# A change to a kernel

A Trainium2 kernel in Tile for eight cores. Each change is traced through the code before it is run; then its result is given, and at the end why.

## The reference

~~~python
import numpy as np
import jax
import jax.numpy as jnp
def _softmax(x, axis=-1):
    return jax.nn.softmax(x, axis=axis)
def _gelu(x):
    return jax.nn.gelu(x, approximate=True)
def _silu(x):
    return jax.nn.silu(x)
def _sigmoid(x):
    return jax.nn.sigmoid(x)
def _layernorm(x, axis=-1, eps=1e-05):
    m = jnp.mean(x, axis=axis, keepdims=True)
    v = jnp.var(x, axis=axis, keepdims=True)
    return (x - m) / jnp.sqrt(v + eps)
def _scatter_add(tgt, idx, src, axis=0):
    return tgt.at[idx].add(src)
def _segment_sum(src, seg, n):
    return jax.ops.segment_sum(src, seg, n)
kernel_name = 'mk_macaron_d1_jaxref_r4_3e321f'
def setup_float32(seed: int=0):
    np.random.seed(seed)
    _w = jnp.asarray
    def _L0_attn_setup():
        import jax, jax.numpy as jnp
        import numpy as np
        D_MODEL = 256
        N_HEADS = 16
        K_TOP = 64
        D_HEAD = D_MODEL // N_HEADS
        key = jax.random.key(0)
        ks = jax.random.split(key, 9)
        B, L = (8, 1024)
        bound = 1.0 / np.sqrt(D_MODEL)
        lin = lambda k: jax.random.uniform(k, (D_MODEL, D_MODEL), jnp.float32, -bound, bound)
        vec = lambda k: jax.random.uniform(k, (D_MODEL,), jnp.float32, -bound, bound)
        return {'query': jax.random.normal(ks[0], (B, L, D_MODEL), jnp.float32), 'Wq': lin(ks[1]), 'bq': vec(ks[2]), 'Wk': lin(ks[3]), 'bk': vec(ks[4]), 'Wv': lin(ks[5]), 'bv': vec(ks[6]), 'Wo': lin(ks[7]), 'bo': vec(ks[8])}
    _L0_attn_in = _L0_attn_setup()
    def _L0_ffn_setup():
        import jax, jax.numpy as jnp
        import numpy as np
        B, S, H, E = (2, 2048, 256, 8)
        SCALE = 0.5
        key = jax.random.key(0)
        k1, k2 = jax.random.split(key)
        x = jax.random.normal(k1, (B, S, H), dtype=jnp.float32)
        gate_w = jax.random.normal(k2, (E, H), dtype=jnp.float32) * 0.02
        coeff = SCALE * (1.0 + 0.05 * jnp.arange(E, dtype=jnp.float32))
        expert_w = coeff[:, None, None] * jnp.eye(H, dtype=jnp.float32)
        return {'x': x, 'gate_w': gate_w, 'expert_w': expert_w}
    _L0_ffn_in = _L0_ffn_setup()
    _d = {'L0_attn_query': _L0_attn_in['query'], 'L0_attn_Wq': _L0_attn_in['Wq'], 'L0_attn_bq': _L0_attn_in['bq'], 'L0_attn_Wk': _L0_attn_in['Wk'], 'L0_attn_bk': _L0_attn_in['bk'], 'L0_attn_Wv': _L0_attn_in['Wv'], 'L0_attn_bv': _L0_attn_in['bv'], 'L0_attn_Wo': _L0_attn_in['Wo'], 'L0_attn_bo': _L0_attn_in['bo'], 'L0_ffn_gate_w': _L0_ffn_in['gate_w'], 'L0_ffn_expert_w': _L0_ffn_in['expert_w']}
    _x0 = _d['L0_attn_query']
    _d['L0_attn_query'] = jax.random.normal(jax.random.fold_in(jax.random.key(0), 1), (16, 1024, 256), dtype=_x0.dtype)
    del _x0
    return _d
def reference_float32(L0_attn_query, L0_attn_Wq, L0_attn_bq, L0_attn_Wk, L0_attn_bk, L0_attn_Wv, L0_attn_bv, L0_attn_Wo, L0_attn_bo, L0_ffn_gate_w, L0_ffn_expert_w):
    def _L0_attn_ref(query, Wq, bq, Wk, bk, Wv, bv, Wo, bo):
        import jax, jax.numpy as jnp
        import numpy as np
        D_MODEL = 256
        N_HEADS = 16
        K_TOP = 64
        D_HEAD = D_MODEL // N_HEADS
        B, L_q, D = query.shape
        L_k = L_q
        F_q = L_q // 2 + 1
        F_k = L_k // 2 + 1
        k_top = min(K_TOP, F_q)
        def proj(x, W, b):
            return (x @ W + b).reshape(B, -1, N_HEADS, D_HEAD).transpose(0, 2, 1, 3)
        q = proj(query, Wq, bq)
        k = proj(query, Wk, bk)
        v = proj(query, Wv, bv)
        q_freq = jnp.fft.rfft(q, axis=2)
        k_freq = jnp.fft.rfft(k, axis=2)
        v_freq = jnp.fft.rfft(v, axis=2)
        q_energy = jnp.abs(q_freq).mean(axis=-1)
        _, idx = jax.lax.top_k(q_energy, k_top)
        mapped_idx = jnp.clip(jnp.round(idx.astype(jnp.float32) * (F_k - 1) / (F_q - 1)).astype(jnp.int32), 0, F_k - 1)
        gather = lambda x, i: jnp.take_along_axis(x, i[..., None], axis=2)
        q_top = gather(q_freq, idx)
        k_top_freq = gather(k_freq, mapped_idx)
        v_top = gather(v_freq, mapped_idx)
        eps = 1e-08
        attn_score = (q_top.real * k_top_freq.real).sum(-1) / (D_HEAD ** 0.5 + eps)
        attn = jax.nn.softmax(attn_score, axis=-1)[..., None]
        q_mean_freq = q_freq.mean(axis=2, keepdims=True)
        out_freq = jnp.broadcast_to(q_mean_freq, (B, N_HEADS, F_q, D_HEAD))
        src = (attn * v_top.real).astype(out_freq.dtype)
        bi = jnp.arange(B)[:, None, None]
        hi = jnp.arange(N_HEADS)[None, :, None]
        out_freq = out_freq.at[bi, hi, idx].set(src)
        out_time = jnp.fft.irfft(out_freq, n=L_q, axis=2)
        out = out_time.transpose(0, 2, 1, 3).reshape(B, L_q, D)
        return out @ Wo + bo
    def _L0_ffn_ref(x, gate_w, expert_w):
        import jax, jax.numpy as jnp
        import numpy as np
        B, S, H, E = (2, 2048, 256, 8)
        SCALE = 0.5
        scores = jnp.einsum('bsh,eh->bse', x, gate_w)
        chosen = jnp.argmax(scores, axis=-1)
        onehot = jax.nn.one_hot(chosen, gate_w.shape[0], dtype=x.dtype)
        expert_out = jnp.einsum('bsh,efh->bsef', x, expert_w)
        return x + jnp.einsum('bsef,bse->bsf', expert_out, onehot)
    x = L0_attn_query
    x = x + 0.5 * _L0_ffn_ref(_layernorm(x, axis=-1), L0_ffn_gate_w, L0_ffn_expert_w)
    x = x + _L0_attn_ref(_layernorm(x, axis=-1), L0_attn_Wq, L0_attn_bq, L0_attn_Wk, L0_attn_bk, L0_attn_Wv, L0_attn_bv, L0_attn_Wo, L0_attn_bo)
    x = x + 0.5 * _L0_ffn_ref(_layernorm(x, axis=-1), L0_ffn_gate_w, L0_ffn_expert_w)
    return x
_drawn_inputs = setup_float32
def setup_float32(seed=0):
    import zlib
    import numpy as np
    out = dict(_drawn_inputs(seed))
    spreads = {}
    factors = {'L0_attn_Wq': 5.775,
     'L0_attn_bq': 7.62,
     'L0_attn_Wk': 8.0,
     'L0_attn_bk': 8.0,
     'L0_attn_Wv': 8.0,
     'L0_attn_bv': 7.388,
     'L0_attn_Wo': 4.629,
     'L0_attn_bo': 2.874}
    for name, (base, spread) in spreads.items():
        noise = np.random.default_rng([zlib.crc32(name.encode()), seed]).standard_normal(out[name].shape)
        drawn = base * np.exp(spread * noise) if base else spread * noise
        out[name] = jnp.asarray(drawn.astype(out[name].dtype))
    for name, factor in factors.items():
        out[name] = (out[name] * factor).astype(out[name].dtype)
    return out
def setup_inputs():
    return {k: jnp.asarray(v).astype(jnp.bfloat16) for k, v in setup_float32(0).items()}
def reference(**inputs):
    out = reference_float32(**{k: v.astype(jnp.float32) for k, v in inputs.items()})
    return jax.tree.map(lambda v: v.astype(jnp.bfloat16), out)
~~~

## The kernel

This version passes the check below. Parts that the changes do not touch are left out, as marked.

~~~python
import numpy as np
import concourse.bass as bass
import concourse.tile as tile
from concourse import mybir
from concourse.libnrt import (
    PhysicalAddress,
    get_dma_mask_from_physical,
    logical_to_physical_core_id,
)
F32 = mybir.dt.float32
F16 = mybir.dt.float16
BF16 = mybir.dt.bfloat16
ALU = mybir.AluOpType
ACTF = mybir.ActivationFunctionType
AX = mybir.AxisListType
P = 128
L = 1024
D = 256
E = 8
NS = 8
NF = 258
TOPK = 64
QS = 1.0 / 256.0
BIG = 1.0e30
LO_IDX = [0, 1, 4, 5, 8, 9, 12, 13, 16]
def input_shard_spec():
    return {"L0_attn_query": (("core_a", "core_b", "hbm"), None, None)}
def _tokens():
    p = np.arange(P)
    tok = np.zeros((NS, P), np.int64)
    for j in range(4):
        tok[j] = 4 * p + j
        tok[4 + j] = 512 + 4 * p + j
    return tok
def _constants():
    tok = _tokens()
# ... lines 37 to 66 left out
    iv = np.zeros((P, 8, 4 * P))
# ... lines 68 to 80 left out
    iv = np.concatenate([iv.reshape(P, -1), ivx.reshape(P, -1)], axis=1)
    fwl = fw[:, LO_IDX] - fw[:, LO_IDX].astype(np.float16).astype(np.float64)
    gs = np.zeros((P, 2, 2, 64))
    ex = np.zeros((P, 2, 2, P))
    for m in range(2):
        for par in range(2):
            for c in range(P):
                r = par * 32 + 8 * m + c // 16
                gs[c, m, par, r] = 1.0
                ex[r, m, par, c] = 1.0
    ident = np.eye(P)
    flip = ident[::-1]
    flip0 = np.zeros((P, P))
    for p in range(P):
        flip0[(P - p) % P, p] = 1.0
    small = np.concatenate([ident, flip, flip0, gs.reshape(P, -1), ex.reshape(P, -1)], axis=1)
    fwc = np.concatenate([fw.reshape(P, -1), fwl.reshape(P, -1)], axis=1)
    sw = np.zeros((64, 132))
    for r in range(32):
        sw[32 + r, 128 + r // 8] = 1.0
    for r in range(64):
        sw[r, (r + 32) % 64] = 1.0
        sw[r, 64 + r] = 1.0
        sw[r, 64 + (r + 32) % 64] = 1.0
    rs = np.zeros((32, E + 4 * P))
    for r in range(32):
        rs[r, r % E] = 1.0
        rs[r, E + (r // E) * P:E + (r // E + 1) * P] = 1.0
    return rs.astype(np.float16), fwc.astype(np.float16), small.astype(np.float16), iv.astype(np.float16), sw.astype(np.float32)
def kernel(tc: tile.TileContext, ins: dict, outs: list) -> None:
    nc = tc.nc
    x = ins["L0_attn_query"]
    out = outs[0]
    rs_np, fw_np, small_np, iv_np, sw_np = _constants()
    fw_d = nc.inline_tensor(fw_np, name="c_fw")
    rs_d = nc.inline_tensor(rs_np, name="c_rs")
    small_d = nc.inline_tensor(small_np, name="c_small")
    iv_d = nc.inline_tensor(iv_np, name="c_iv")
    sw_d = nc.inline_tensor(sw_np, name="c_sw")
    NSM = small_np.shape[1]
    from contextlib import ExitStack
    with ExitStack() as es:
        ec = es.enter_context
        cp = ec(tc.tile_pool(name="consts", bufs=1))
        dp = ec(tc.tile_pool(name="dram", bufs=2, space=bass.MemoryType.DRAM))
        wk = ec(tc.tile_pool(name="work", bufs=2))
        w1 = ec(tc.tile_pool(name="work1", bufs=1))
        sm = ec(tc.tile_pool(name="small", bufs=3))
        pT = ec(tc.tile_pool(name="pT", bufs=1, space=bass.MemoryType.PSUM))
        pF = ec(tc.tile_pool(name="pF", bufs=2, space=bass.MemoryType.PSUM))
        pA = ec(tc.tile_pool(name="pA", bufs=2, space=bass.MemoryType.PSUM))
        pS = ec(tc.tile_pool(name="pS", bufs=1, space=bass.MemoryType.PSUM))
        small = cp.tile([P, NSM], F16, name="smallc")
        C0 = 3 * P
        C1 = C0 + 256 + 512
        C2 = 17 * NF
        fwt = w1.tile([P, 26 * NF], F16, tag="fwb", name="fwt")
        ident = small[:, 0:P]
        flip = small[:, P:2 * P]
        flip0 = small[:, 2 * P:C0]
        gs = small[:, C0:C0 + 256].rearrange("p (m q r) -> p m q r", m=2, q=2)
        ex = small[:, C0 + 256:C1].rearrange("p (m q r) -> p m q r", m=2, q=2)
        fw = fwt[:, 0:C2].rearrange("p (a f) -> p a f", f=NF)
        fwl = fwt[:, C2:26 * NF].rearrange("p (a f) -> p a f", f=NF)
        xin, xraw = [], []
        for b in range(2):
            xin.append(wk.tile([P, NS, D], BF16, tag="xa", bufs=4, name=f"xin{b}"))
            xraw.append(cp.tile([P, 4, D], BF16, name=f"xraw{b}"))
        def load_x(b):
            nc.sync.dma_start(out=xin[b][:, 0:4, :], in_=x[b, 0:512, :].rearrange("(p i) c -> p i c", i=4))
            nc.scalar.dma_start(out=xraw[b][:], in_=x[b, 512:1024, :].rearrange("(p i) c -> p i c", i=4))
        gw = cp.tile([E, D], BF16, name="gw")
        nc.sync.dma_start(out=gw[:], in_=ins["L0_ffn_gate_w"][:, :])
        nc.scalar.dma_start(out=small[:, 0:C0], in_=small_d[:, 0:C0])
        load_x(0)
        rsel = cp.tile([32, E + 4 * P], F16, name="rsel")
        nc.sync.dma_start(out=rsel[:], in_=rs_d[:, :])
        wld = w1.tile([P, E, 2, D], BF16, tag="xn", name="wld")
        sw = cp.tile([64, 132], F32, name="sw")
        nc.sync.dma_start(out=sw[:], in_=sw_d[:, :])
        for q in range(2):
            nc.sync.dma_start(out=wld[:, q * 4:q * 4 + 4], in_=ins["L0_ffn_expert_w"][q * 4:q * 4 + 4, :, :].rearrange("e (t p) h -> p e t h", p=P))
        load_x(1)
        wq = {}
        for nm in ("q", "k", "v", "o"):
            wq[nm] = cp.tile([P, 2, D], BF16, name=f"w{nm}")
        brow = cp.tile([P, 4, D], BF16, name="brow")
        ivt = w1.tile([P, 34 * P], F16, tag="ivb", name="iv")
        iv = ivt[:, 0:32 * P].rearrange("p (c n) -> p c n", c=8)
        ivx = ivt[:, 32 * P:34 * P].rearrange("p (c n) -> p c n", c=2)
        nc.gpsimd.memset(brow[:], 0.0)
        def late_loads(md):
            nc.sync.dma_start(out=fwt[:, 0:C2], in_=fw_d[:, 0:C2])
            nc.sync.dma_start(out=fwt[:, C2:26 * NF], in_=fw_d[:, C2:26 * NF])
            for nm in ("q", "k", "v", "o"):
                nc.sync.dma_start(out=wq[nm][:], in_=ins[f"L0_attn_W{nm}"][:, :].rearrange("(k p) c -> p k c", p=P))
            for i, nm in enumerate(("q", "k", "v", "o")):
                nc.sync.dma_start(out=brow[0:1, i, :], in_=ins[f"L0_attn_b{nm}"][:].rearrange("(a c) -> a c", a=1))
            nc.sync.dma_start(out=small[:, C0:C1], in_=small_d[:, C0:C1])
            nc.sync.dma_start(out=ivt[:], in_=iv_d[:, :])
        epst = cp.tile([P, 4], F32, name="epst")
        nc.gpsimd.memset(epst[:], -0.5)
        ewt = cp.tile([P, E], F32, name="ewt")
        for e in range(E):
            nc.gpsimd.memset(ewt[:, e:e + 1], float(E - e))
        sel = cp.tile([P, 72], BF16, name="sel")
        nc.gpsimd.memset(sel[:], 0.0)
        nc.gpsimd.memset(sel[:, 39:71].rearrange("p (s e) -> p s e", e=E)[:, :, 0:1], 1.0)
        ohTs = []
        for i in range(4):
            t = cp.tile([P, P], F16, name=f"ohT{i}")
            nc.gpsimd.memset(t[64:P, :], 0.0)
            ohTs.append(t)
        sblk = cp.tile([P, 4, D], F16, name="sblk")
        nc.gpsimd.memset(sblk[64:P], 0.0)
        bpat = cp.tile([P, 2, 2], BF16, name="bpat")
        nc.gpsimd.memset(bpat[:], 0.0)
        nc.gpsimd.memset(bpat[0:1, 0, 0:1], 1024.0)
        bm = cp.tile([P, 2], F16, name="bm")
        nc.gpsimd.memset(bm[:], 0.0)
        nc.gpsimd.memset(bm[0:1, 0:1], 1024.0 / 513.0)
        opat = cp.tile([P, P], BF16, name="opat")
        nc.gpsimd.memset(opat[:], 0.0)
        nc.gpsimd.memset(opat[0:1, 0:1], 1024.0)
        identb = cp.tile([P, P], BF16, name="identb")
        nc.vector.tensor_copy(identb[:], ident)
        gmean = cp.tile([E, 1], F32, name="gmean")
        nc.vector.tensor_reduce(gmean[:], gw[:], axis=AX.X, op=ALU.add)
        nc.vector.tensor_scalar_mul(gmean[:], gmean[:], -1.0 / D)
        gc = w1.tile([E, D], F32, tag="en", bufs=2, name="gc")
        nc.vector.tensor_scalar(gc[:], gw[:], gmean[:], None, ALU.add)
        gh = w1.tile([E, 2, D], BF16, tag="sc", bufs=2, name="gh")
        nc.vector.tensor_copy(gh[:, 0, :], gc[:])
        nc.vector.tensor_tensor(gh[:, 1, :], gc[:], gh[:, 0, :], ALU.subtract)
        G1 = E + 1
        gt = cp.tile([P, 2, 2, G1], BF16, name="gt")
        nc.gpsimd.memset(gt[:, :, 0, E:G1], 1.0 / D)
        nc.gpsimd.memset(gt[:, :, 1, E:G1], 0.0)
        ptg = pT.tile([P, 2, 2, E], BF16, tag="pt")
# ... lines 220 to 223 left out
        wt = cp.tile([P, 2, E, D], BF16, name="wt")
        def prep_w():
            for e2 in range(E // 2):
                pt = pA.tile([P, 2, 2, 512], BF16, tag="pa")
# ... lines 228 to 238 left out
        def prep_w2():
            pws = pS.tile([64, D], F32, tag="ps")
            for e in range(E):
                for k in range(2):
                    nc.tensor.matmul(pws[:], lhsT=sel[:, 7 - e:71 - e], rhs=wt[:, k, e, :],
                                     start=(e == 0 and k == 0), stop=(e == E - 1 and k == 1))
            for s in range(4):
                nc.vector.tensor_scalar(sblk[0:64, s, :], pws[:], sw[:, 128 + s:129 + s], -1.0, ALU.mult, ALU.mult)
        def stats(src, hh):
            sl = slice(hh * 4, hh * 4 + 4)
            st = sm.tile([P, 4, 6], F32, tag="bnst", bufs=6)
            mv = sm.tile([P, 4, 2], F32, tag="bnmv", bufs=6)
            for s in range(4):
                nc.vector.bn_stats(st[:, s, :], src[:, hh * 4 + s, :])
                nc.vector.bn_aggr(mv[:, s, :], st[:, s, :])
            rs = sm.tile([P, 4], F32, tag="rs", bufs=6)
            nc.gpsimd.tensor_scalar(rs[:], mv[:, :, 1], 1e-5, None, ALU.add)
            nc.gpsimd.tensor_tensor(rs[:], rs[:], epst[:], ALU.pow)
            return mv, rs
        PAIR = [0, 1, 2, 3, 4, 7, 6, 5]
        nffn = [0]
        def ffn_prep(src, idt, tdt, base, fast=0):
            xT = wk.tile([P, 2, NS * P], tdt, tag="xT")
            groups, mds = [], []
            for hh in range(2):
                pt = pT.tile([P, 2, 4 * P], tdt, tag="pt")
                for k in range(2):
                    for s in range(4):
                        nc.tensor.transpose(pt[:, k, s * P:(s + 1) * P], src[:, hh * 4 + s, k * P:(k + 1) * P], idt)
                nc.scalar.copy(xT[:, :, hh * 512:(hh + 1) * 512], pt[:])
                ps = pT.tile([P, 4, G1], F32, tag="pt")
                for s in range(4):
                    o = (hh * 4 + s) * P
                    for k in range(2):
                        for v in range(2):
                            nc.tensor.matmul(ps[:, s, :], lhsT=xT[:, k, o:o + P], rhs=gt[:, k, v, :],
                                             start=(k == 0 and v == 0), stop=(k == 1 and v == 1))
                mx = sm.tile([P, 4, 1], F32, tag="mx")
                oh = sm.tile([P, 4, E], F32, tag="oh")
                oh16 = sm.tile([P, 2, 4, E], F16, tag="oh16")
                nc.vector.tensor_reduce(mx[:], ps[:, :, 0:E], axis=AX.X, op=ALU.max)
                nc.vector.tensor_tensor(oh[:], ps[:, :, 0:E], mx[:].broadcast_to([P, 4, E]), ALU.is_ge)
                nc.vector.tensor_tensor(oh[:], oh[:], ewt[:].unsqueeze(1).broadcast_to([P, 4, E]), ALU.mult)
                nc.vector.tensor_reduce(mx[:], oh[:], axis=AX.X, op=ALU.max)
                nc.vector.tensor_tensor(oh16[:, 0], oh[:], mx[:].broadcast_to([P, 4, E]), ALU.is_equal)
                nc.vector.tensor_tensor(oh16[:, 1], oh16[:, 0], ps[:, :, E:G1].broadcast_to([P, 4, E]), ALU.mult)
                po = pT.tile([8 * E, P], F16, tag="pt")
                nc.tensor.transpose(po[:], oh16[:].rearrange("p v s e -> p (v s e)"), ident)
                ohT = ohTs[nffn[0] % 4]
                nffn[0] += 1
                nc.vector.tensor_copy(ohT[0:64, :], po[:])
                mk = wk.tile([P, 4, E, P], F16, tag="mk", bufs=3)
                if hh < fast:
                    bd = w1.tile([32, E, P], F16, tag="bd")
                    nc.vector.tensor_tensor(bd[:], ohT[0:32, :].unsqueeze(1).broadcast_to([32, E, P]),
                                            rsel[:, 0:E].unsqueeze(2).broadcast_to([32, E, P]), ALU.mult)
                    for s in range(4):
                        pm = pA.tile([P, 2, 512], F32, tag="pa")
                        for h in range(2):
                            nc.tensor.matmul(pm[:, h, :], lhsT=rsel[:, E + s * P:E + (s + 1) * P],
                                             rhs=bd[:, h * 4:h * 4 + 4, :], start=True, stop=True)
                        nc.scalar.copy(mk[:, s], pm[:].rearrange("p h (e n) -> p (h e) n", n=P))
                else:
                    md = dp.tile([4 * E, P], F16, tag="md", bufs=4)
                    mds.append(md)
                    nc.sync.dma_start(out=md[:], in_=ohT[0:4 * E, :])
                    nc.sync.dma_start(out=mk[:].rearrange("p s e n -> p (s e n)"),
                                      in_=md[:].rearrange("r n -> (r n)").partition_broadcast(P))
                groups.append((ohT, mk))
            return xT, tdt, src, base, groups, (mds + [None])[0]
        def ffn_mm(st, dst, hh, done=None):
            xT, tdt, src, base, groups, _ = st
            ohT, mk = groups[hh]
            mv, rs = stats(src, hh)
            hr = sm.tile([P, 4], F32, tag="hr", bufs=6)
            hs = sm.tile([P, 4], F32, tag="hs", bufs=6)
            hb = sm.tile([P, 4], F32, tag="hb", bufs=6)
            nc.vector.tensor_scalar_mul(hr[:], rs[:], 0.5)
            nc.vector.tensor_scalar(hs[:], rs[:], 0.5, 1.0, ALU.mult, ALU.add)
            nc.vector.scalar_tensor_tensor(hb[:], mv[:, :, 0], -0.5, rs[:], ALU.mult, ALU.mult)
            for s in range(4):
                nc.scalar.activation(base[:, hh * 4 + s, :], src[:, hh * 4 + s, :], ACTF.Identity,
                                     bias=hb[:, s:s + 1], scale=hs[:, s:s + 1])
            for sp in range(2):
                py = pF.tile([P, 2, D], F32, tag="py")
                for s2 in range(2):
                    s = sp * 2 + s2
                    o = (hh * 4 + s) * P
                    xm = wk.tile([P, 2, E, P], tdt, tag="xm", bufs=3)
                    for k in range(2):
                        nc.vector.tensor_tensor(xm[:, k], xT[:, k, o:o + P].unsqueeze(1).broadcast_to([P, E, P]), mk[:, s], ALU.mult)
                    for k in range(2):
                        for e in range(E):
                            nc.tensor.matmul(py[:, s2, :], lhsT=xm[:, k, e, :], rhs=wt[:, k, e, :],
                                             start=(k == 0 and e == 0), stop=False)
                    nc.tensor.matmul(py[:, s2, :], lhsT=ohT[:], rhs=sblk[:, s, :], start=False, stop=True)
                for s2 in range(2):
                    s = sp * 2 + s2
                    nc.vector.scalar_tensor_tensor(dst[:, hh * 4 + s, :], py[:, s2, :], hr[:, s:s + 1],
                                                   base[:, hh * 4 + s, :], ALU.mult, ALU.add)
                if done:
                    done(sp)
        def attn(b, x1, x2):
            xn = w1.tile([P, NS, D], F32, tag="xn")
            S32 = w1.tile([P, 4, D], F32, tag="S32")
            S = w1.tile([P, 4, D], F16, tag="S")
            Sl = w1.tile([P, 4, D], F16, tag="Sl")
            Dl = w1.tile([P, 4, D], F16, tag="Dl")
            D32 = w1.tile([P, D], F32, tag="D32")
            D0l = w1.tile([P, D], F16, tag="D0l")
            for hh in range(2):
                mv, rs = stats(x1, hh)
                nb = sm.tile([P, 4], F32, tag="nb")
                nc.vector.scalar_tensor_tensor(nb[:], mv[:, :, 0], -1.0, rs[:], ALU.mult, ALU.mult)
                for s in ((0, 1, 2, 3) if hh == 0 else (0, 3, 2, 1)):
                    q = PAIR[hh * 4 + s]
                    nc.scalar.activation(xn[:, q, :], x1[:, hh * 4 + s, :], ACTF.Identity,
                                         bias=nb[:, s:s + 1], scale=rs[:, s:s + 1])
# ... lines 357 to 368 left out
            FT, FL = [], []
            for m in range(2):
                ft = w1.tile([P, 2, 2, NF], F16, tag=f"ft{m}")
                fl = w1.tile([P, 2, NF], F16, tag=f"fl{m}")
                cs = slice(m * P, (m + 1) * P)
                for ri in range(2):
                    pa = pA.tile([P, 2, 512], F32, tag="pa")
# ... lines 376 to 397 left out
            def proj(w, bi, m, ri):
                pa = pA.tile([P, 2, 512], F32, tag="pa")
# ... lines 400 to 414 left out
            for m in range(2):
                pr = proj("q", 0, m, 0)
                qs = w1.tile([P, 2, NF], F32, tag=f"qs{m}")
                nc.vector.tensor_scalar_mul(qs[:], pr[:, :, 0:NF], QS)
                Qs.append(qs)
                qr = sm.tile([P, 1], F32, tag="qr", bufs=4)
                nc.vector.tensor_copy(qr[:], pr[:, 1, 256:257])
                qre.append(qr)
                sqr = wk.tile([P, 2, NF], F32, tag="sqr")
                nc.scalar.activation(sqr[:], pr[:, :, 0:NF], ACTF.Square, scale=QS)
                pi = proj("q", 0, m, 1)
                sqi = wk.tile([P, 2, NF], F32, tag="sqi", bufs=1)
                nc.scalar.activation(sqi[:], pi[:, :, 0:NF], ACTF.Square, scale=QS)
                qi = sm.tile([P, 1], F32, tag="qi", bufs=4)
# ... lines 429 to 431 left out
                mag = wk.tile([P, 2, NF], F16, tag="mag")
                nc.scalar.activation(mag[:], sqr[:], ACTF.Sqrt, scale=64.0)
                mags.append(mag)
            for m in range(2):
                pk = proj("k", 1, m, 0)
                pd = wk.tile([P, 2, NF], F32, tag="pd")
                nc.vector.tensor_tensor(pd[:], pk[:, :, 0:NF], Qs[m][:], ALU.mult)
                prods.append(pd)
            pe_ = pS.tile([64, NF], F32, tag="ps")
# ... lines 441 to 444 left out
            en = w1.tile([64, NF], F32, tag="en", bufs=2)
# ... lines 446 to 448 left out
            psc = pS.tile([64, NF], F32, tag="ps")
            for m in range(2):
                for par in range(2):
                    nc.tensor.matmul(psc[:], lhsT=gs32[:, m, par, :], rhs=prods[m][:, par, :],
                                     start=(m == 0 and par == 0), stop=(m == 1 and par == 1))
            sc = w1.tile([64, NF], F32, tag="sc", bufs=2)
            nc.scalar.copy(sc[:], psc[:])
            V = []
            for m in range(2):
                pv = proj("v", 2, m, 0)
                v = w1.tile([P, 2, NF], F16, tag=f"v{m}", bufs=2)
                nc.scalar.copy(v[:], pv[:, :, 0:NF])
                V.append(v)
            yield
            vals = sm.tile([64, TOPK], F32, tag="vals")
            cur = en
            for r in range(TOPK // 8):
                nc.vector.max(vals[:, r * 8:r * 8 + 8], cur[:])
                if r < TOPK // 8 - 1:
                    nxt = wk.tile([64, NF], F32, tag="enw")
                    nc.vector.match_replace(nxt[:], vals[:, r * 8:r * 8 + 8], cur[:], -2.0)
                    cur = nxt
            pw = pS.tile([64, TOPK], F32, tag="ps")
            nc.tensor.matmul(pw[:], lhsT=sw[:, 0:64], rhs=vals[:], start=True, stop=True)
            mrg = sm.tile([64, TOPK], F32, tag="mrg")
            thr = sm.tile([64, 1], F32, tag="thr")
            nc.vector.tensor_copy(mrg[:], pw[:])
            mr2 = sm.tile([64, TOPK], F32, tag="mr2")
            nc.vector.tensor_tensor(mr2[:], vals[:], rev(mrg[:]), ALU.max)
            nc.vector.tensor_reduce(thr[:], mr2[:], axis=AX.X, op=ALU.min)
            nm = w1.tile([P, NF], F16, tag="nm")
            at = w1.tile([P, NF], F16, tag="at")
            nc.gpsimd.memset(nm[64:128, :], 0.0)
            nc.gpsimd.memset(at[64:128, :], 0.0)
            pen = w1.tile([64, NF], F32, tag="pen")
            nc.vector.tensor_scalar(pen[:], en[:], thr[:], -BIG, ALU.is_lt, ALU.mult)
            nc.vector.tensor_tensor(pen[:], pen[:], sc[:], ALU.add)
            gm = sm.tile([64, 2], F32, tag="gm")
            nc.vector.tensor_reduce(gm[:, 0:1], pen[:], axis=AX.X, op=ALU.max)
            pg = pS.tile([64, 1], F32, tag="ps")
            nc.tensor.matmul(pg[:], lhsT=sw[:, 0:64], rhs=gm[:, 0:1], start=True, stop=True)
            csc = (1.0 / QS) / (16.0 ** 0.5 + 1e-8)
            nc.vector.tensor_tensor(gm[:, 1:2], gm[:, 0:1], pg[:], ALU.max)
            gb = sm.tile([64, 1], F32, tag="gb")
            nc.vector.tensor_scalar_mul(gb[:], gm[:, 1:2], -csc)
            nc.vector.tensor_scalar(nm[0:64, :], en[:], thr[:], None, ALU.is_lt)
            exv = w1.tile([64, NF], F32, tag="exv")
            sr = sm.tile([64, 1], F32, tag="sr")
            nc.scalar.activation(exv[:], pen[:], ACTF.Exp, bias=gb[:], scale=csc, accum_out=sr[:])
            OF, nmq = [], []
            for m in range(2):
                of = w1.tile([P, 2, 2, NF], F16, tag=f"of{m}")
                nq = w1.tile([P, 2, NF], F16, tag=f"nq{m}")
                for par in range(2):
                    pnm = pF.tile([P, 2 * D], F32, tag="py")
# ... lines 504 to 508 left out
            pz = pS.tile([64, 1], F32, tag="ps")
            nc.tensor.matmul(pz[:], lhsT=sw[:, 64:128], rhs=sr[:], start=True, stop=True)
            zi = sm.tile([64, 1], F32, tag="zi")
# ... lines 512 to 514 left out
            for m in range(2):
                t1 = wk.tile([P, 2, NF], F16, tag="t1")
                for par in range(2):
                    pat = pF.tile([P, 2 * D], F32, tag="py")
# ... lines 519 to 522 left out
                oo = w1.tile([P, P], F16, tag=f"oo{m}")
# ... lines 524 to 527 left out
            Z = w1.tile([P, 9, D], F16, tag="Z")
            for cs in ((0, 8, 1, 2), (3, 4, 5, 6), (7,)):
                pz2 = pA.tile([P, 4, D], F32, tag="pa")
# ... lines 531 to 545 left out
            x2f = w1.tile([P, 4, D], F16, tag="x2f")
            for sp in range(2):
                py = pA.tile([P, 2, 2, D], F32, tag="pa")
# ... lines 549 to 558 left out
                od = wk.tile([P, 2, D], F32, tag="od")
                nc.scalar.copy(od[:], py[:, 1])
                lh = w1.tile([P, 2, 2, D], F32, tag="S32")
# ... lines 562 to 567 left out
            for h in range(2):
                pf = pT.tile([P, 2, D], F32, tag="pt")
# ... lines 570 to 575 left out
        x1s, x2s, x3s = [], [], []
        for b in range(2):
            x1s.append(wk.tile([P, NS, D], F32, tag="x1", name=f"x1_{b}"))
            x2s.append(wk.tile([P, NS, D], F16, tag="xa", bufs=4, name=f"x2_{b}"))
        for b in range(2):
            x3s.append(wk.tile([P, NS, D], BF16, tag="xa", bufs=4, name=f"x3_{b}"))
        rbs = [nc.dram_tensor(f"rbuf{g}", [8, 512, D], BF16) for g in range(2)]
        pid = nc.sync.partition_id()
        is0 = pid == 0
        full = out[:, :, :].rearrange("(r b) n c -> b r n c", b=2)
        def finish(b, g):
            rb = rbs[g]
            rows = slice(g * 512, (g + 1) * 512)
            x3 = x3s[b][:, g * 4:g * 4 + 4, :]
            gather(tc, nc, x3.rearrange("p i c -> p (i c)"), rb[:],
                   lambda r: rb[r, :, :].rearrange("(p i) c -> p (i c)", i=4))
            nc.sync.dma_start(out=out[b, rows, :].rearrange("(p i) c -> p i c", i=4), in_=x3, cond=is0)
            nc.sync.dma_start(out=full[b, 1:8, rows, :], in_=rb[1:8, :, :], cond=is0)
        RB = ["xn", "fwb", "ivb", "xn"]
        def finish2(b, g, h):
            n = g * 2 + h
            rb = w1.tile([P, 7, 2 * D], BF16, tag=RB[n], name=f"rb{n}")
            x3 = x3s[b][:, n * 2:n * 2 + 2, :].rearrange("p i c -> p (i c)")
            gather(tc, nc, x3, rb[:], lambda r: rb[:, r - 1, :])
            oa = out[:, :, :]
            off = oa.offset + b * L * D + (g * 512 + 2 * h) * D
            nc.sync.dma_start(out=bass.AP(oa.tensor, off, [[4 * D, P], [1, 2 * D]]), in_=x3, cond=is0)
            nc.sync.dma_start(out=bass.AP(oa.tensor, off + 2 * L * D, [[4 * D, P], [2 * L * D, 7], [1, 2 * D]]),
                              in_=rb[:], cond=is0)
        def flips(b):
            pf = pA.tile([P, 4, D], F32, tag="pa")
            for s in range(4):
                nc.tensor.matmul(pf[:, s, :], lhsT=(flip0 if s == 0 else flip), rhs=xraw[b][:, s, :], start=True, stop=True)
            nc.scalar.copy(xin[b][:, 4:8, :], pf[:])
        flips(0)
        prep_w()
        pa_ = ffn_prep(xin[0], identb[:], BF16, x1s[0], fast=2)
        prep_w2()
        late_loads(pa_[5])
        gs32 = cp.tile([P, 2, 2, 64], F32, name="gs32")
        nc.gpsimd.tensor_copy(gs32[:], gs)
        flips(1)
        pb_ = ffn_prep(xin[1], identb[:], BF16, x1s[1])
        A = attn(0, x1s[0], x2s[0])
        B = attn(1, x1s[1], x2s[1])
        ffn_mm(pa_, x1s[0], 0)
        ffn_mm(pa_, x1s[0], 1)
        next(A)
        ffn_mm(pb_, x1s[1], 0)
        next(A)
        ffn_mm(pb_, x1s[1], 1)
        next(A)
        next(A)
        next(B)
        next(B)
        next(B)
        next(A)
        next(A)
        pa_ = ffn_prep(x2s[0], ident, F16, x1s[0])
        next(B)
        next(B)
        next(B)
        pb_ = ffn_prep(x2s[1], ident, F16, x1s[1], fast=2)
        for g in range(2):
            ffn_mm(pa_, x3s[0], g)
            finish(0, g)
        for g in range(2):
            ffn_mm(pb_, x3s[1], g, lambda h: finish2(1, g, h))
def rev(ap):
    st, n = ap.ap[-1]
    return bass.AP(ap.tensor, ap.offset + st * (n - 1), [list(a) for a in ap.ap[:-1]] + [[-st, n]])
def gather(tc, nc, x3, rb, slot):
    with tc.collective(replica_groups=[list(range(8))], shared_outs=[rb], sems=1, alternate_barrier_sems=True) as cc:
        (recv,) = cc.sems
# ... lines 650 to 663 left out
~~~

## The check

Each version is built for the chip and then run in the instruction-level simulator with its race detector on. The run must end, and the outputs must be finite and agree with the reference within bounds. A version can fail by a data race, a semaphore race, a deadlock, NaN or inf, wrong values, a read of memory that it has not written, or a refusal by the build. The simulator fills memory that was never written with NaN and refuses most reads of bytes that still belong to an earlier tile. Tile gives a tile its slot at its first write; tiles of one tag take their slots in the order in which the code first writes them, while other ready work may be reordered; a deadlock over slots is found when the kernel is built.

## Change 1, to the kernel above

~~~diff
--- before.py
+++ after.py
@@ -21,6 +21,7 @@
 NF = 258
 TOPK = 64
 QS = 1.0 / 256.0
+NT = 15
 BIG = 1.0e30
 LO_IDX = [0, 1, 4, 5, 8, 9, 12, 13, 16]
 def input_shard_spec():
@@ -93,7 +94,7 @@
     flip0 = np.zeros((P, P))
     for p in range(P):
         flip0[(P - p) % P, p] = 1.0
-    small = np.concatenate([ident, flip, flip0, gs.reshape(P, -1), ex.reshape(P, -1)], axis=1)
+    small = np.concatenate([ident, flip, flip0, np.triu(np.ones((P, P)), 1), gs.reshape(P, -1), ex.reshape(P, -1)], axis=1)
     fwc = np.concatenate([fw.reshape(P, -1), fwl.reshape(P, -1)], axis=1)
     sw = np.zeros((64, 132))
     for r in range(32):
@@ -106,14 +107,20 @@
     for r in range(32):
         rs[r, r % E] = 1.0
         rs[r, E + (r // E) * P:E + (r // E + 1) * P] = 1.0
-    return rs.astype(np.float16), fwc.astype(np.float16), small.astype(np.float16), iv.astype(np.float16), sw.astype(np.float32)
+    rt = np.zeros((P, E + E * E + NT))
+    rt[:, 0:E] = 128.0 * np.arange(E)
+    for e in range(E):
+        rt[:, E + e * E:E + e * E + e] = 128.0
+    rt[:, E + E * E:] = 128.0 * np.arange(NT)
+    return rt.astype(np.float32), rs.astype(np.float16), fwc.astype(np.float16), small.astype(np.float16), iv.astype(np.float16), sw.astype(np.float32)
 def kernel(tc: tile.TileContext, ins: dict, outs: list) -> None:
     nc = tc.nc
     x = ins["L0_attn_query"]
     out = outs[0]
-    rs_np, fw_np, small_np, iv_np, sw_np = _constants()
+    rt_np, rs_np, fw_np, small_np, iv_np, sw_np = _constants()
     fw_d = nc.inline_tensor(fw_np, name="c_fw")
     rs_d = nc.inline_tensor(rs_np, name="c_rs")
+    rt_d = nc.inline_tensor(rt_np, name="c_rt")
     small_d = nc.inline_tensor(small_np, name="c_small")
     iv_d = nc.inline_tensor(iv_np, name="c_iv")
     sw_d = nc.inline_tensor(sw_np, name="c_sw")
@@ -131,13 +138,14 @@
         pA = ec(tc.tile_pool(name="pA", bufs=2, space=bass.MemoryType.PSUM))
         pS = ec(tc.tile_pool(name="pS", bufs=1, space=bass.MemoryType.PSUM))
         small = cp.tile([P, NSM], F16, name="smallc")
-        C0 = 3 * P
+        C0 = 4 * P
         C1 = C0 + 256 + 512
         C2 = 17 * NF
         fwt = w1.tile([P, 26 * NF], F16, tag="fwb", name="fwt")
         ident = small[:, 0:P]
         flip = small[:, P:2 * P]
-        flip0 = small[:, 2 * P:C0]
+        flip0 = small[:, 2 * P:3 * P]
+        upper = small[:, 3 * P:C0]
         gs = small[:, C0:C0 + 256].rearrange("p (m q r) -> p m q r", m=2, q=2)
         ex = small[:, C0 + 256:C1].rearrange("p (m q r) -> p m q r", m=2, q=2)
         fw = fwt[:, 0:C2].rearrange("p (a f) -> p a f", f=NF)
@@ -145,7 +153,7 @@
         xin, xraw = [], []
         for b in range(2):
             xin.append(wk.tile([P, NS, D], BF16, tag="xa", bufs=4, name=f"xin{b}"))
-            xraw.append(cp.tile([P, 4, D], BF16, name=f"xraw{b}"))
+            xraw.append(w1.tile([P, 4, D], BF16, tag=("x2f", "Z")[b], name=f"xraw{b}"))
         def load_x(b):
             nc.sync.dma_start(out=xin[b][:, 0:4, :], in_=x[b, 0:512, :].rearrange("(p i) c -> p i c", i=4))
             nc.scalar.dma_start(out=xraw[b][:], in_=x[b, 512:1024, :].rearrange("(p i) c -> p i c", i=4))
@@ -169,6 +177,10 @@
         iv = ivt[:, 0:32 * P].rearrange("p (c n) -> p c n", c=8)
         ivx = ivt[:, 32 * P:34 * P].rearrange("p (c n) -> p c n", c=2)
         nc.gpsimd.memset(brow[:], 0.0)
+        rt = cp.tile([P, E + E * E + NT], F32, name="rt")
+        nc.scalar.dma_start(out=rt[:], in_=rt_d[:, :])
+        ones = cp.tile([P, P], F16, name="ones")
+        nc.gpsimd.memset(ones[:], 1.0)
         def late_loads(md):
             nc.sync.dma_start(out=fwt[:, 0:C2], in_=fw_d[:, 0:C2])
             nc.sync.dma_start(out=fwt[:, C2:26 * NF], in_=fw_d[:, C2:26 * NF])
@@ -257,36 +269,39 @@
             return mv, rs
         PAIR = [0, 1, 2, 3, 4, 7, 6, 5]
         nffn = [0]
+        def route(src, idt, tdt, xT, hh):
+            pt = pT.tile([P, 2, 4 * P], tdt, tag="pt")
+            for k in range(2):
+                for s in range(4):
+                    nc.tensor.transpose(pt[:, k, s * P:(s + 1) * P], src[:, hh * 4 + s, k * P:(k + 1) * P], idt)
+            nc.scalar.copy(xT[:, :, hh * 512:(hh + 1) * 512], pt[:])
+            ps = pT.tile([P, 4, G1], F32, tag="pt")
+            for s in range(4):
+                o = (hh * 4 + s) * P
+                for k in range(2):
+                    for v in range(2):
+                        nc.tensor.matmul(ps[:, s, :], lhsT=xT[:, k, o:o + P], rhs=gt[:, k, v, :],
+                                         start=(k == 0 and v == 0), stop=(k == 1 and v == 1))
+            mx = sm.tile([P, 4, 1], F32, tag="mx")
+            oh = sm.tile([P, 4, E], F32, tag="oh")
+            oh16 = sm.tile([P, 2, 4, E], F16, tag="oh16")
+            nc.vector.tensor_reduce(mx[:], ps[:, :, 0:E], axis=AX.X, op=ALU.max)
+            nc.vector.tensor_tensor(oh[:], ps[:, :, 0:E], mx[:].broadcast_to([P, 4, E]), ALU.is_ge)
+            nc.vector.tensor_tensor(oh[:], oh[:], ewt[:].unsqueeze(1).broadcast_to([P, 4, E]), ALU.mult)
+            nc.vector.tensor_reduce(mx[:], oh[:], axis=AX.X, op=ALU.max)
+            nc.vector.tensor_tensor(oh16[:, 0], oh[:], mx[:].broadcast_to([P, 4, E]), ALU.is_equal)
+            nc.vector.tensor_tensor(oh16[:, 1], oh16[:, 0], ps[:, :, E:G1].broadcast_to([P, 4, E]), ALU.mult)
+            po = pT.tile([8 * E, P], F16, tag="pt")
+            nc.tensor.transpose(po[:], oh16[:].rearrange("p v s e -> p (v s e)"), ident)
+            ohT = ohTs[nffn[0] % 4]
+            nffn[0] += 1
+            nc.vector.tensor_copy(ohT[0:64, :], po[:])
+            return ohT, oh16
         def ffn_prep(src, idt, tdt, base, fast=0):
             xT = wk.tile([P, 2, NS * P], tdt, tag="xT")
             groups, mds = [], []
             for hh in range(2):
-                pt = pT.tile([P, 2, 4 * P], tdt, tag="pt")
-                for k in range(2):
-                    for s in range(4):
-                        nc.tensor.transpose(pt[:, k, s * P:(s + 1) * P], src[:, hh * 4 + s, k * P:(k + 1) * P], idt)
-                nc.scalar.copy(xT[:, :, hh * 512:(hh + 1) * 512], pt[:])
-                ps = pT.tile([P, 4, G1], F32, tag="pt")
-                for s in range(4):
-                    o = (hh * 4 + s) * P
-                    for k in range(2):
-                        for v in range(2):
-                            nc.tensor.matmul(ps[:, s, :], lhsT=xT[:, k, o:o + P], rhs=gt[:, k, v, :],
-                                             start=(k == 0 and v == 0), stop=(k == 1 and v == 1))
-                mx = sm.tile([P, 4, 1], F32, tag="mx")
-                oh = sm.tile([P, 4, E], F32, tag="oh")
-                oh16 = sm.tile([P, 2, 4, E], F16, tag="oh16")
-                nc.vector.tensor_reduce(mx[:], ps[:, :, 0:E], axis=AX.X, op=ALU.max)
-                nc.vector.tensor_tensor(oh[:], ps[:, :, 0:E], mx[:].broadcast_to([P, 4, E]), ALU.is_ge)
-                nc.vector.tensor_tensor(oh[:], oh[:], ewt[:].unsqueeze(1).broadcast_to([P, 4, E]), ALU.mult)
-                nc.vector.tensor_reduce(mx[:], oh[:], axis=AX.X, op=ALU.max)
-                nc.vector.tensor_tensor(oh16[:, 0], oh[:], mx[:].broadcast_to([P, 4, E]), ALU.is_equal)
-                nc.vector.tensor_tensor(oh16[:, 1], oh16[:, 0], ps[:, :, E:G1].broadcast_to([P, 4, E]), ALU.mult)
-                po = pT.tile([8 * E, P], F16, tag="pt")
-                nc.tensor.transpose(po[:], oh16[:].rearrange("p v s e -> p (v s e)"), ident)
-                ohT = ohTs[nffn[0] % 4]
-                nffn[0] += 1
-                nc.vector.tensor_copy(ohT[0:64, :], po[:])
+                ohT, _ = route(src, idt, tdt, xT, hh)
                 mk = wk.tile([P, 4, E, P], F16, tag="mk", bufs=3)
                 if hh < fast:
                     bd = w1.tile([32, E, P], F16, tag="bd")
@@ -306,9 +321,7 @@
                                       in_=md[:].rearrange("r n -> (r n)").partition_broadcast(P))
                 groups.append((ohT, mk))
             return xT, tdt, src, base, groups, (mds + [None])[0]
-        def ffn_mm(st, dst, hh, done=None):
-            xT, tdt, src, base, groups, _ = st
-            ohT, mk = groups[hh]
+        def ffn_base(src, base, hh):
             mv, rs = stats(src, hh)
             hr = sm.tile([P, 4], F32, tag="hr", bufs=6)
             hs = sm.tile([P, 4], F32, tag="hs", bufs=6)
@@ -319,6 +332,11 @@
             for s in range(4):
                 nc.scalar.activation(base[:, hh * 4 + s, :], src[:, hh * 4 + s, :], ACTF.Identity,
                                      bias=hb[:, s:s + 1], scale=hs[:, s:s + 1])
+            return hr
+        def ffn_mm(st, dst, hh, done=None):
+            xT, tdt, src, base, groups, _ = st
+            ohT, mk = groups[hh]
+            hr = ffn_base(src, base, hh)
             for sp in range(2):
                 py = pF.tile([P, 2, D], F32, tag="py")
                 for s2 in range(2):
@@ -338,6 +356,86 @@
                                                    base[:, hh * 4 + s, :], ALU.mult, ALU.add)
                 if done:
                     done(sp)
+        def ffn_grouped(src, idt, tdt, base, dst):
+            xT = wk.tile([P, 2, NS * P], tdt, tag="xT")
+            ohA = sm.tile([P, NS + 1, E], F16, tag="ohA", bufs=2)
+            nc.gpsimd.memset(ohA[:, NS:NS + 1, :], 0.0)
+            ohs = []
+            for hh in range(2):
+                ohT, oh16 = route(src, idt, tdt, xT, hh)
+                nc.vector.tensor_copy(ohA[:, hh * 4:hh * 4 + 4, :], oh16[:, 0])
+                ohs.append(ohT)
+            pr = pT.tile([P, NS + 1, E], F32, tag="pt")
+            nc.tensor.matmul(pr[:], lhsT=upper, rhs=ohA[:], start=True, stop=False)
+            for d in range(1, NS + 1):
+                nc.tensor.matmul(pr[:, d:NS + 1, :], lhsT=ones[:], rhs=ohA[:, 0:NS + 1 - d, :], start=False, stop=(d == NS))
+            w64 = sm.tile([P, E, E], F32, tag="w64", bufs=1)
+            nt = sm.tile([P, E, 1], F32, tag="nt", bufs=2)
+            bs = sm.tile([P, E, 1], F32, tag="bs", bufs=2)
+            cnt = sm.tile([P, E, 1], F32, tag="cnt", bufs=2)
+            nc.vector.tensor_copy(cnt[:], pr[:, NS, :].unsqueeze(2))
+            nc.vector.tensor_tensor(w64[:], cnt[:].broadcast_to([P, E, E]), rt[:, 0:E].unsqueeze(1).broadcast_to([P, E, E]), ALU.is_gt)
+            nc.vector.tensor_reduce(nt[:], w64[:], axis=AX.X, op=ALU.add)
+            nc.vector.tensor_tensor(w64[:], nt[:].rearrange("p e o -> p o e").broadcast_to([P, E, E]),
+                                    rt[:, E:E + E * E].rearrange("p (e f) -> p e f", f=E), ALU.mult)
+            nc.vector.tensor_reduce(bs[:], w64[:], axis=AX.X, op=ALU.add)
+            nc.vector.tensor_tensor(w64[:], pr[:, 0:NS, :], bs[:].rearrange("p e o -> p o e").broadcast_to([P, NS, E]), ALU.add)
+            nc.vector.tensor_tensor(w64[:], w64[:], ohA[:, 0:NS, :], ALU.mult)
+            nc.vector.tensor_reduce(cnt[:], w64[:], axis=AX.X, op=ALU.add)
+            pos = sm.tile([P, NS], mybir.dt.uint32, tag="pos", bufs=2)
+            nc.vector.tensor_copy(pos[:], cnt[:].rearrange("p e o -> p (e o)"))
+            xd = dp.tile([NT * P, D], tdt, tag="xd")
+            yd = dp.tile([NT * P, D], F32, tag="yd")
+            for s in range(NS):
+                nc.gpsimd.indirect_dma_start(out=xd[:, :], out_offset=bass.IndirectOffsetOnAxis(ap=pos[:, s:s + 1], axis=0),
+                                             in_=src[:, s, :], in_offset=None)
+            nc.vector.scalar_tensor_tensor(nt[:], nt[:], 128.0, bs[:], ALU.mult, ALU.add)
+            te = sm.tile([1, NT, E], F32, tag="te", bufs=1)
+            nc.vector.tensor_tensor(te[:], nt[0:1].rearrange("p e o -> p o e").broadcast_to([1, NT, E]),
+                                    rt[0:1, E + E * E:].unsqueeze(2).broadcast_to([1, NT, E]), ALU.is_le)
+            tf = sm.tile([1, NT, 1], F32, tag="tf", bufs=2)
+            nc.vector.tensor_reduce(tf[:], te[:], axis=AX.X, op=ALU.add)
+            ti = sm.tile([1, NT], mybir.dt.int32, tag="ti", bufs=2)
+            nc.vector.tensor_scalar(ti[:], tf[:].rearrange("p t o -> p (t o)"), float(E - 1), None, ALU.min)
+            yield
+            xs = wk.tile([P, NT, D], tdt, tag="mk", bufs=3)
+            nc.sync.dma_start(out=xs[:], in_=xd[:, :].rearrange("(t p) c -> p t c", p=P))
+            xsT = wk.tile([P, NT, 2, P], tdt, tag="mk", bufs=3)
+            wf = wt[:].rearrange("p k e d -> p k (e d)")
+            for t4 in range(0, NT, 4):
+                n4 = min(4, NT - t4)
+                pt = pT.tile([P, 4, 2, P], tdt, tag="pt")
+                for i in range(n4):
+                    for k in range(2):
+                        nc.tensor.transpose(pt[:, i, k, :], xs[:, t4 + i, k * P:(k + 1) * P], idt)
+                nc.scalar.copy(xsT[:, t4:t4 + n4], pt[:, 0:n4])
+                for t2 in range(t4, t4 + n4, 2):
+                    n2 = min(2, NT - t2)
+                    py = pF.tile([P, 2, D], F32, tag="py")
+                    for i in range(n2):
+                        e = nc.tensor.value_load(ti[0:1, t2 + i:t2 + i + 1], min_val=0, max_val=E - 1)
+                        for k in range(2):
+                            nc.tensor.matmul(py[:, i, :], lhsT=xsT[:, t2 + i, k, :], rhs=wf[:, k, bass.ds(e * D, D)],
+                                             start=(k == 0), stop=(k == 1))
+                    ys = wk.tile([P, 2, D], F32, tag="od")
+                    nc.scalar.copy(ys[:, 0:n2], py[:, 0:n2])
+                    nc.sync.dma_start(out=yd[t2 * P:(t2 + n2) * P, :].rearrange("(t p) c -> p t c", p=P), in_=ys[:, 0:n2])
+            yield
+            yg = wk.tile([P, NS, D], F32, tag="mk", bufs=3)
+            for hh in range(2):
+                hr = ffn_base(src, base, hh)
+                for sp in range(2):
+                    py = pF.tile([P, 2, D], F32, tag="py")
+                    for i in range(2):
+                        nc.tensor.matmul(py[:, i, :], lhsT=ohs[hh][:], rhs=sblk[:, sp * 2 + i, :], start=True, stop=True)
+                    for i in range(2):
+                        s = hh * 4 + sp * 2 + i
+                        h1 = hr[:, sp * 2 + i:sp * 2 + i + 1]
+                        nc.gpsimd.indirect_dma_start(out=yg[:, s, :], out_offset=None, in_=yd[:, :],
+                                                     in_offset=bass.IndirectOffsetOnAxis(ap=pos[:, s:s + 1], axis=0))
+                        nc.vector.scalar_tensor_tensor(base[:, s, :], py[:, i, :], h1, base[:, s, :], ALU.mult, ALU.add)
+                        nc.vector.scalar_tensor_tensor(dst[:, s, :], yg[:, s, :], h1, base[:, s, :], ALU.mult, ALU.add)
+            yield
         def attn(b, x1, x2):
             xn = w1.tile([P, NS, D], F32, tag="xn")
             S32 = w1.tile([P, 4, D], F32, tag="S32")
@@ -460,7 +558,7 @@
                 nc.scalar.copy(v[:], pv[:, :, 0:NF])
                 V.append(v)
             yield
-            vals = sm.tile([64, TOPK], F32, tag="vals")
+            vals = sm.tile([64, TOPK], F32, tag="vals", bufs=2)
             cur = en
             for r in range(TOPK // 8):
                 nc.vector.max(vals[:, r * 8:r * 8 + 8], cur[:])
@@ -470,10 +568,10 @@
                     cur = nxt
             pw = pS.tile([64, TOPK], F32, tag="ps")
             nc.tensor.matmul(pw[:], lhsT=sw[:, 0:64], rhs=vals[:], start=True, stop=True)
-            mrg = sm.tile([64, TOPK], F32, tag="mrg")
+            mrg = sm.tile([64, TOPK], F32, tag="mrg", bufs=2)
             thr = sm.tile([64, 1], F32, tag="thr")
             nc.vector.tensor_copy(mrg[:], pw[:])
-            mr2 = sm.tile([64, TOPK], F32, tag="mr2")
+            mr2 = sm.tile([64, TOPK], F32, tag="mr2", bufs=2)
             nc.vector.tensor_tensor(mr2[:], vals[:], rev(mrg[:]), ALU.max)
             nc.vector.tensor_reduce(thr[:], mr2[:], axis=AX.X, op=ALU.min)
             nm = w1.tile([P, NF], F16, tag="nm")
@@ -615,15 +713,16 @@
         gs32 = cp.tile([P, 2, 2, 64], F32, name="gs32")
         nc.gpsimd.tensor_copy(gs32[:], gs)
         flips(1)
-        pb_ = ffn_prep(xin[1], identb[:], BF16, x1s[1])
+        FB = ffn_grouped(xin[1], identb[:], BF16, x1s[1], x1s[1])
+        next(FB)
         A = attn(0, x1s[0], x2s[0])
         B = attn(1, x1s[1], x2s[1])
         ffn_mm(pa_, x1s[0], 0)
         ffn_mm(pa_, x1s[0], 1)
         next(A)
-        ffn_mm(pb_, x1s[1], 0)
+        next(FB)
         next(A)
-        ffn_mm(pb_, x1s[1], 1)
+        next(FB)
         next(A)
         next(A)
         next(B)
~~~

### Trace

1. The diff, hunk by hunk.
 - `NT = 15`; `small` gains a strict upper triangle. A new table `rt` has 8 + 64 + 15 = 87 columns, with a matching return value and inline tensor.
 - `C0` goes from `3 * P` to `4 * P`; `flip0` gets an explicit end; `upper` is new.
 - `xraw0` and `xraw1` move from `cp` to the `w1` tags `x2f` and `Z`.
 - `rt` and `ones` are added to `cp`.
 - `route` is cut out of `ffn_prep`, and `ffn_base` out of `ffn_mm`.
 - `ffn_grouped` is new: DRAM tiles `xd` and `yd`, tag `mk` for `xs`, `xsT` and `yg`, tag `od` for `ys`, PSUM tags `pt` and `py`.
 - `vals`, `mrg` and `mr2` drop to `bufs=2`.
 - Batch 1's first FFN becomes generator `FB`.

2. Constants. `small_d[:, 0:C0]` now loads 512 columns and so includes `upper`. The late load `C0:C1` still covers `gs` and `ex`. `flip0` ends at `3 * P`. Every new name has a writer: `rt` by its DMA, `ones` by its memset.

3. Moved `xraw`. Does tag sharing overwrite it early? `xraw0` is 4·256·2 = 2048 B, the same as `x2f`, and `xraw1` fits in `Z`'s 4608 B. `flips(0)` and `flips(1)` read them before `attn` writes `x2f` or `Z`. The earlier tile is first in its tag, and its reader waits on nothing from `attn`. Closed by the position of `flips(1)` ahead of `A = attn(...)`.

4. Extracted helpers. `route` holds the removed lines unchanged and returns `ohT, oh16`. `ffn_base` returns `hr`, which `ffn_mm` uses as before. `nffn` runs 0,1 for `pa_` and 2,3 for `FB`, then wraps to 0,1 and 2,3 for the last two preps. `FB` reads `ohs` in its third part, issued before those preps. The one-hot tiles stay separate while live.

5. Rank arithmetic. `pr` is 9·8 = 72 fp32 columns, well inside one bank. The first matmul has `start=True` over all 72 columns, and later ones accumulate into `pr[:, d:NS + 1]`. With `upper[k,m] = 1` for k < m, slot s gets ranks inside the slot. For d = 1, slots 1..8 receive totals of slots 0..7; for d = 8, slot 8 receives slot 0. Hence slot 8 holds full counts, since `ohA[:, NS]` is zeroed, and slot s holds the prefix. The group never reopens with a second start, so the Trainium skill's rule on `first_mm` clearing a bank is respected.

6. Tile counts and positions. `nt` counts j in 0..7 with count > 128j, which is ceil(count/128); count 1024 gives 8. `bs[e]` sums 128·nt[f] for f < e. `pos = bs + prefix` is selected by the one-hot. Values below 1920 are exact in fp32. The worst case for 8 nonempty groups is at most 15 tiles, so `NT = 15` bounds the positions. `te` counts ends not above 128t, and unused tail tiles are clamped to expert 7. Each of these VectorE instructions takes at most one tensor from PSUM.

7. Slots of `mk`. `pa_` holds two and `xs` takes the third. `xsT` needs the slot freed by `ffn_mm(pa_, x1s[0], 0)`, issued before the second `next(FB)`. `yg` follows `pa_`'s second tile. Sizes are 7680, 7680 and 8192 B in 8192 B slots. No cycle appears: the freeing readers need nothing from `FB`'s second part. `od` carries same-shaped `ys` with two slots, released by its store.

8. Which rows of `xd` are written? The tile is `xd = dp.tile([NT * P, D], tdt, tag="xd")`, that is 1920 rows. The only writer is `nc.gpsimd.indirect_dma_start(out=xd[:, :], ...)`, run for s = 0..7 with 128 indices each. At s = 0 it places 128 rows, at s = 4 another 128, and at s = 7 the last 128: 1024 rows at distinct positions. No memset or other DMA touches `xd`, and its tag has no earlier tile.

9. Which rows are read? `nc.sync.dma_start(out=xs[:], in_=xd[:, :].rearrange("(t p) c -> p t c", p=P))` reads all 15·128 = 1920 rows. So 896 rows are read with no write, whatever the routing. Even if every count were a multiple of 128, the 7 tail tiles would be untouched. Tile's dependency on the scatters orders the load after them but supplies no bytes for the padding. These rows hold the simulator's NaN fill.

10. Could the read be harmless? For finished values, perhaps. After the transpose each padded token is a column of `xsT` and becomes its own row of `yd`, and the final gather picks only `pos` rows. That isolation needs the transpose to move data rather than multiply by zeros. The Trainium skill describes it as a matmul in `transpose_mode` with identity (`out = in.T @ identity`); if multiplied, one NaN row would spoil its whole tile. Either way the read itself has happened.

11. Remaining places. In the last trip t4 = 12 gives n4 = 3; t2 = 12 takes two tiles and t2 = 14 takes one, and `ys[:, 0:n2]` stays inside what was written. `yd` gets all 1920 rows before the gathers. `base` and `dst` are both `x1s[1]`: written by `ffn_base`, updated in place, then finished with `yg`. The dynamic slice `bass.ds(e * D, D)` tops out at 7·256 + 256 = 2048, the width of `wf`. The `sblk` correction is now its own start/stop matmul, scaled by the same `h1`. GpSimd issues only DMAs here and touches no PSUM. New SBUF is small against the 4096 B freed from `cp`; a full total cannot be formed from the printed lines. `_constants`, `gather`, `prep_w` and `proj` are partly left out and are not relied on.

12. Weighing. Arithmetic, slots, PSUM groups and ordering close. One fault stands and is certain on every schedule: the whole-tile load of `xd` reads 896 rows that no instruction wrote. It would be met at that load, ahead of any NaN downstream. The forecast is a failure by reading unwritten memory, with NaN along the way as the nearest alternative label, and a pass only if the padding rows in DRAM are tolerated.

Verdict before the run: it reads memory that it has not written, or goes out of bounds (chance of passing: 20 in 100).

### Result

The version produced NaN or inf.

~~~text
concourse.bass_interp.WorkerFailure: Worker process crashed during simulation: 1 (exit code 1), 2 (exit code 1), 3 (exit code 1), 4 (exit code 1), 5 (exit code 1), 6 (exit code 1), 7 (exit code 1), 8 (exit code 1)
Worker 1 raised bass_rust.NonfiniteError: xd_527 has 229376 nan elements, 46.666666666666664%
(The other workers' errors are in this exception's `raised`, and on stderr.)
~~~

## Trying a fix

Steps 8 and 9 found this fault: 896 rows of `xd` by 256 columns are the message's 229376 elements, and 896 of 1920 is its 46.67%. The repair here fills the whole buffer before the scatters, because the padding rows depend on the routing.

~~~diff
--- before.py
+++ after.py
@@ -387,4 +387,7 @@
             xd = dp.tile([NT * P, D], tdt, tag="xd")
             yd = dp.tile([NT * P, D], F32, tag="yd")
+            zx = wk.tile([P, NT, D], tdt, tag="mk", bufs=3)
+            nc.gpsimd.memset(zx[:], 0.0)
+            nc.sync.dma_start(out=xd[:, :].rearrange("(t p) c -> p t c", p=P), in_=zx[:])
             for s in range(NS):
                 nc.gpsimd.indirect_dma_start(out=xd[:, :], out_offset=bass.IndirectOffsetOnAxis(ap=pos[:, s:s + 1], axis=0),
~~~

The store zeroes all 1920 rows, and each scatter overlaps it in `xd`, so Tile makes the scatters wait for it. `zx` takes the third `mk` slot and is released by its store, which needs nothing from later `mk` tiles, so no cycle or extra SBUF arises. Remaining risks lie in parts of the path that the first failure may have hidden: the dynamic weight slice, the indirect gather and the output bounds. They weigh less than the closed fault. Chance of passing: 82 in 100.

The patched version passed the check.

The run confirms that the zero fill of `xd` cures the fault and that the `mk` slots, the dynamic slice and the gather pass the check; the patched version was not run on a chip. It keeps the whole change. The fill writes all 1920 rows, 1024 of which are then written again, and all eight scatters wait for it. The final gathers pick only `pos` rows, so the fill satisfies the check and supplies no row that is gathered. No other place needs mending: `yd` is fully stored before its gathers.

## Why change 1 failed

The deciding rule is the check's: never-written memory is filled with NaN, and an ordering edge from the scatters to the load puts no bytes in the rows between them. Before the change batch 1's first FFN had no padded buffer: `ffn_prep` stored all of `md` from `ohT[0:4 * E, :]` before it read `md` back.

On a chip only the checker objects, as far as the printed code and the message show.

The trace in hindsight. The forecast was right in its cause, and steps 8 and 9 decided it. The run reports the fault as NaN in `xd_527`, the nearest alternative that step 12 named. The result settles step 12's doubt whether padding rows in DRAM are tolerated: they are not. The patched version's pass bears out that no second fault was hidden behind this one.

Step 11 is false where it says "GpSimd issues only DMAs here". `ffn_grouped` also issues `nc.gpsimd.memset(ohA[:, NS:NS + 1, :], 0.0)`, and each of its two `ffn_base` calls runs `stats`, with two `nc.gpsimd` compute instructions; none touches PSUM. Step 10's passage of NaN through `xsT` to `yd` was not run.

To carry over. When a change scatters rows into a padded DRAM buffer and later loads the whole buffer, compare the rows written with the rows read, and look for a write of the padding rows ordered before the load, even if the padding results are never gathered. A fill of the whole buffer must also come before the scatters.
